# A change to a kernel

A Trainium2 kernel in raw Bass. Each change is traced through the code before it is run; then its result is given, and at the end why.

## The inputs

From the reference program:

~~~python
kernel_name = 'mk_prb_d1_jaxref_r8_49c55d'
_drawn_inputs = setup_inputs
def setup_inputs(seed: int=0):
    np.random.seed(seed)
    _w = jnp.asarray
    def _L0_attn_setup():
        import jax, jax.numpy as jnp
        import numpy as np
        D_MODEL = 256
        HEADS = 16
        HEAD_DIM = D_MODEL // HEADS
        key = jax.random.key(seed)
        k1, k2, k3 = jax.random.split(key, 3)
        B, S = (1, 256)
        x = jax.random.normal(k1, (B, S, D_MODEL), dtype=jnp.float32)
        Wqkv_w = jax.random.normal(k2, (D_MODEL + 2 * HEAD_DIM, D_MODEL), dtype=jnp.float32) * D_MODEL ** (-0.5)
        Wqkv_b = jnp.zeros((D_MODEL + 2 * HEAD_DIM,), dtype=jnp.float32)
        out_w = jax.random.normal(k3, (D_MODEL, D_MODEL), dtype=jnp.float32) * D_MODEL ** (-0.5)
        out_b = jnp.zeros((D_MODEL,), dtype=jnp.float32)
        return {'x': x, 'Wqkv_w': Wqkv_w, 'Wqkv_b': Wqkv_b, 'out_w': out_w, 'out_b': out_b}
    _L0_attn_in = _L0_attn_setup()
    def _L0_ffn_setup():
        import jax, jax.numpy as jnp
        import numpy as np
        D_MODEL = 256
        FFN_HIDDEN = 256
        N_EXPERTS = 16
        TOP_K = 4
        key = jax.random.key(seed)
        k1, k2, k3, k4, k5 = jax.random.split(key, 5)
        scale = 1.0 / np.sqrt(D_MODEL)
        x = jax.random.normal(k1, (2, 512, D_MODEL), dtype=jnp.float32)
        w_router = jax.random.normal(k2, (N_EXPERTS, D_MODEL), dtype=jnp.float32) * scale
        w_gate = jax.random.normal(k3, (N_EXPERTS, D_MODEL, FFN_HIDDEN), dtype=jnp.float32) * scale
        w_up = jax.random.normal(k4, (N_EXPERTS, D_MODEL, FFN_HIDDEN), dtype=jnp.float32) * scale
        w_down = jax.random.normal(k5, (N_EXPERTS, FFN_HIDDEN, D_MODEL), dtype=jnp.float32) * (1.0 / np.sqrt(FFN_HIDDEN))
        return {'x': x, 'w_router': w_router, 'w_gate': w_gate, 'w_up': w_up, 'w_down': w_down}
    _L0_ffn_in = _L0_ffn_setup()
    _d = {'L0_attn_x': _L0_attn_in['x'], 'L0_attn_Wqkv_w': _L0_attn_in['Wqkv_w'], 'L0_attn_Wqkv_b': _L0_attn_in['Wqkv_b'], 'L0_attn_out_w': _L0_attn_in['out_w'], 'L0_attn_out_b': _L0_attn_in['out_b'], 'L0_ffn_w_router': _L0_ffn_in['w_router'], 'L0_ffn_w_gate': _L0_ffn_in['w_gate'], 'L0_ffn_w_up': _L0_ffn_in['w_up'], 'L0_ffn_w_down': _L0_ffn_in['w_down']}
    _x0 = _d['L0_attn_x']
    _d['L0_attn_x'] = jax.random.normal(jax.random.fold_in(jax.random.key(seed), 1), (8, 256, 256), dtype=_x0.dtype)
    del _x0
    return _d
def setup_inputs(seed=0):
    import zlib
    import numpy as np
    out = dict(_drawn_inputs(seed))
    spreads = {'L0_attn_Wqkv_b': (0.0, 0.1), 'L0_attn_out_b': (0.0, 0.1)}
    factors = {}
    for name, (base, spread) in spreads.items():
        noise = np.random.default_rng([zlib.crc32(name.encode()), seed]).standard_normal(out[name].shape)
        drawn = base * np.exp(spread * noise) if base else spread * noise
        out[name] = jnp.asarray(drawn.astype(out[name].dtype))
    for name, factor in factors.items():
        out[name] = (out[name] * factor).astype(out[name].dtype)
    return out
~~~

## The kernel

This version passes the check below. Parts that the changes do not touch are left out, as marked.

~~~python
from contextlib import ExitStack
import concourse.bass as bass
from concourse import mybir
ALU = mybir.AluOpType
ACT = mybir.ActivationFunctionType
AX = mybir.AxisListType
F32 = mybir.dt.float32
F32R = mybir.dt.float32r
BF16 = mybir.dt.bfloat16
I32 = mybir.dt.int32
U32 = mybir.dt.uint32
F16 = mybir.dt.float16
P = 128
# ... lines 14 to 23 left out
def attention_and_experts(nc, x, wqkv, bqkv, wout, bout, wrouter, wgate, wup, wdown, out):
    B, S, D = x.shape
# ... lines 26 to 32 left out
    GT = 4
# ... lines 34 to 37 left out
    QC = 32
# ... lines 39 to 49 left out
    QSCALE = float(HD) ** -0.5
# ... lines 51 to 55 left out
    with ExitStack() as ctx:
# ... lines 57 to 60 left out
        bank = ctx.enter_context(nc.psum_tensor("bank", [P, 8, 512], F32))
        with nc.sbuf_tensor("early", [P, (E - 4) * KC * 2 * F], F32) as early:
            with nc.sbuf_tensor("qs_wgu", [P, 2, H, HALF], F32R) as qs_wgu:
# ... lines 64 to 88 left out
        nm = sb("nm", [P, 2, QC], F32R)
        ident = sb("ident", [P, P])
# ... lines 91 to 110 left out
        at = 0
        def choice_part(n):
            nonlocal at
            at += n
            return choice[:, at - n:at]
# ... lines 116 to 146 left out
        with nc.sbuf_tensor("qs_late", [P, 2, 2, H, HALF], F32R) as qs_late:
            pass
        late = sb("late", [P, WORK])
        qs = [qs_wgu[:], qs_late[:, 0], qs_late[:, 1]]
        def carve(region, spans, at=0):
            found = []
            for n in spans:
                found.append(region[:, at:at + n])
                at += n
            assert at <= region.shape[1]
# ... lines 157 to 169 left out
        v_xg, v_xT, v_h, v_hT = carve(late, [NU * (D + E), 2 * D, 2 * F, 2 * F], at=WORK // 2)
# ... lines 171 to 176 left out
        for home, start, n in slot_homes:
            xg += carve(home, [D + E] * n, at=start)
# ... lines 179 to 203 left out
        xT_act = sem("xT_act")
        xT_dve = sem("xT_dve")
        proj_ps = sem("proj_ps")
# ... lines 207 to 237 left out
        qs_padded = sem("qs_padded")
        p1_ps = sem("p1_ps")
# ... lines 240 to 244 left out
        m_in = [sem(f"m_in{b}") for b in range(3)]
# ... lines 246 to 282 left out
        def max_bank_free(N):
            for at in range(N - 1, -1, -1):
                if max_bank(at) == max_bank(N):
                    return at + 1
# ... lines 287 to 294 left out
        def _(sp):
            def load_x(g):
                sp.dma_start(xs[:, g * GT:(g + 1) * GT, :],
# ... lines 298 to 302 left out
            sp.dma_start(wq_nat, wqkv[0:D, :].rearrange("(m p) d -> p m d", p=P)).then_inc(w_in, 16)
            sp.dma_start(wvrk_nat[0:16, :], wqkv[D + HD:D + 2 * HD, :]).then_inc(w_in, 16)
            sp.dma_start(wvrk_nat[16:32, :], wrouter).then_inc(w_in, 16)
            sp.dma_start(wvrk_nat[32:48, :], wqkv[D:D + HD, :]).then_inc(w_in, 16)
            load_x(1)
            for m in range(KC):
                sp.dma_start(bq[:, m:m + 1], bqkv[m * P:(m + 1) * P].rearrange("(h d a) -> d h a", d=HD, a=1),
                             allow_slow_non_contiguous=True).then_inc(b_in, 16)
            sp.wait_ge(consts, 1)
            sp.dma_start(wo_nat, wout.rearrange("(m p) d -> p m d", p=P)).then_inc(wo_in, 16)
            load_x(2)
            load_x(3)
            sp.dma_start(bvrk[64:80, :], column(bqkv[D + HD:D + 2 * HD])).then_inc(b_in, 16)
            for r in range(4):
                sp.dma_start(bvrk[16 * r:16 * r + 16, :], column(bqkv[D:D + HD])).then_inc(b_in, 16)
            sp.dma_start(bo[:, :], bout.partition_broadcast(P)).then_inc(bo_in, 16)
            def load_q(b, half):
                for r in range(2):
                    sp.dma_start(qs[b % 3][32 * r:32 * r + 32, half].rearrange("p (m h) t -> p m (h t)", m=KC).bitcast(F32),
                                 q_d[2 * b + half].rearrange("m a (d h) t -> (a d) m (h t)", d=HD)
                                 ).then_inc(q_in[b % 3][half], 16)
            def zero_odd(part):
                zeros = zero_t[:].rearrange("p t e -> p (t e)")
                rows = odd_d[part * T // 2:(part + 1) * T // 2, :]
                sp.wait_ge(masks, 14)
                sp.dma_start(rows.rearrange("(u p) d -> p u d", p=P), zeros.unsqueeze(1).to_broadcast([P, NT // 2, D])
                             ).then_inc(odd_zeroed, 16)
            def store_xn(g):
                sp.wait_ge(xn_ready, GT * (g + 1))
                sp.dma_start(xn_d[g * GW:(g + 1) * GW, 0:D].rearrange("(u p) d -> p u d", p=P), xn[:, g % 2]
                             ).then_inc(xn_stored[g % 2], 16)
            def store_q(g):
                for m in range(KC):
                    sp.wait_ge(ql_ready, KC * g + m + 1)
                    for a in range(2):
                        sp.dma_start(q_d[4 * g:4 * g + 4, m, a].rearrange("b p t -> p b t"),
                                     qhl[:, g % QBUF, a, m].rearrange("p (b t) -> p b t", b=4).bitcast(F32)
                                     ).then_inc(q_stored[g], 16)
            store_xn(0)
            store_q(0)
            store_xn(1)
            sp.wait_ge(q_stored[0], 64)
            load_q(0, 0)
            load_q(0, 1)
            store_q(1)
            store_xn(2)
            load_q(1, 0)
            load_q(1, 1)
            store_q(2)
            store_xn(3)
            sp.wait_ge(q_stored[1], 64)
            load_q(2, 0)
            store_q(3)
            def load_m(b):
                sp.wait_ge(nm_ready, b + 1)
                for a in range(2):
# ... lines 359 to 364 stand in the diff
                sp.wait_ge(q_stored[g], 64)
            for b in range(B - 1):
                if b and b + 2 < B:
                    sp.wait_ge(s_ps, b * NB)
                    load_q(b + 2, 1)
                load_m(b + 1)
                if b + 3 < B:
                    sp.wait_ge(s_ps, b * NB + NU)
                    load_q(b + 3, 0)
                if b == 4:
                    sp.wait_ge(coef_ready, 2)
                    sp.dma_start(xn_d[:, D:D + E].rearrange("(t p) e -> p t e", p=P), logits).then_inc(coef_stored, 16)
                if b == 5:
                    zero_odd(1)
            for start, stop in ((0, (B - 1) * S), ((B - 1) * S, T)):
                sp.wait_ge(o_added, 2 * (stop // S))
                sp.dma_start(out_rows[start:stop, :].rearrange("(u p) d -> p u d", p=P),
                             xs[:, start // P:stop // P, :]).then_inc(base_stored, 16)
            sp.wait_ge(base_stored, 32)
            sp.wait_ge(merged, 16)
        @block.gpsimd
        def _(pool):
            const = Steps(pool, masks)
            pool.memset(bvrk[:, :], 0.0).then_inc(consts, 1)
            pool.wait_ge(consts, 1)
            for t in (ident, ident_b):
                const(pool.memset(t[:, :], 0.0))
            for t in (ident, ident_b):
# ... lines 393 to 423 left out
            def from_rows(buf):
                for half in range(2):
                    for h in range(0, H, H // 4):
                        pool.tensor_copy(qs[buf][64:96, half, h:h + H // 4].rearrange("p h (u q) -> p (h u) q", q=QC),
# ... lines 428 to 435 left out
            def copy_k(b):
                pool.wait_ge(kl_ready, b // 2 + 1)
                if b >= KBUF:
                    pool.wait_ge(s_ps, (b - KBUF + 1) * NB)
                for at, n, kt in ((0, NU + 1, 0), (NU + 1, NU, 1)):
                    keys = k_all[:, b * S + kt * P:b * S + (kt + 1) * P]
                    pool.tensor_copy(ks[0:64, b % KBUF, at:at + n], keys.unsqueeze(1).to_broadcast([64, n, P])
                                     ).then_inc(k_ready, 1)
            copy_k(0)
# ... lines 445 to 447 left out
            copy_k(1)
            copy_k(2)
# ... lines 450 to 462 left out
                pool.tensor_tensor(logits[:, ts], logits[:, ts], wide(top_w[:, ts, 0:1]), ALU.subtract
                                   ).then_inc(shifted, 1)
            def weigh_choices(part):
                ts, wide = part_of(part)
                pool.wait_ge(exped, part + 1)
                pool.wait_ge(sum_ready, part + 1)
                pool.tensor_tensor(logits[:, ts], probs[:, ts], wide(rowstat[:, ts].unsqueeze(2)), ALU.mult
                                   ).then_inc(coef_ready, 1)
            shift_logits(0)
            weigh_choices(0)
            shift_logits(1)
            copy_k(3)
            pool.wait_ge(k_ready, 8)
            weigh_choices(1)
            pool.wait_ge(coef_ready, 2)
            pool.wait_ge(slots_known, 1)
            pool.wait_ge(xn_stored[1], 32)
            for at in range(0, NT, NT // 4):
                ts = slice(at, at + NT // 4)
                pool.tensor_tensor(cells[:, ts], onehot[:, ts],
                                   probs[:, ts].unsqueeze(2).to_broadcast([P, NT // 4, TOP_K, E]), ALU.mult
                                   ).then_inc(cells_ready, 1)
            pool.wait_ge(cells_ready, 4)
            copy_k(4)
            pool.wait_ge(k_ready, 10)
# ... lines 488 to 494 stand in the diff
                    copy_k(COPIES[t])
                    pool.wait_ge(k_ready, 2 * COPIES[t] + 2)
                if t >= HOTS:
                    pool.wait_ge(list_ps, t - HOTS + 1)
                for c in range(TOP_K):
# ... lines 500 to 506 stand in the diff
            last_row = pool.to_reg(T - 1)
            def gather(j):
                if 4 <= j < 16:
                    pool.wait_ge(s_ps, NB * (B - 2) + 2 * (j - 4))
                if j == 16:
                    pool.wait_ge(s_ps, NB * B)
                if j == 27:
                    pool.wait_ge(pv_ps, 3 * B)
                if j >= RING:
                    pool.wait_ge(y_ready, j - RING + 1)
                pool.indirect_dma_start(
                    xg[j % RING], None, xn_d, bass.IndirectOffsetOnAxis(ap=get_row[:, j:j + 1], axis=0),
                    bounds_check=last_row, oob_is_err=False).then_inc(gathered[j % RING], 16)
            def send(j):
                pool.wait_ge(y_ready, j + 1)
                if j == 0:
                    pool.wait_ge(base_stored, 32)
                elif j == 1:
                    pool.wait_ge(odd_zeroed, 32)
                else:
                    pool.wait_ge(y_sent[(j - 2) % YRING], 16 * ((j - 2) // YRING + 1))
                pool.indirect_dma_start(
                    odd_d if j % 2 else out_rows, bass.IndirectOffsetOnAxis(ap=slots[:, j:j + 1], axis=0), ys[:, j % YRING, :], None,
                    bounds_check=last_row, oob_is_err=False, compute_op=ALU.add).then_inc(y_sent[j % YRING], 16)
            for j in range(RING):
                gather(j)
            have = RING
            for j in range(MT):
                send(j)
                while have < min(MT, RING + (j + 1) * 2 // 3):
                    gather(have)
                    have += 1
            for r in range(RING):
                pool.wait_ge(gathered[r], 16 * uses(r, RING))
            for r in range(YRING):
                pool.wait_ge(y_sent[r], 16 * uses(r, YRING))
            long_rows = "(r a) d -> r (a d)"
            pool.dma_start(out_rows.rearrange(long_rows, a=8), odd_d.rearrange(long_rows, a=8), accum_op=ALU.add,
                           max_dma_last_dim=8192
# ... lines 546 to 554 stand in the diff
            for c in range(KC):
                for m in range(KC):
                    last = pe.transpose(bank[:, 6, c * D + m * P:c * D + (m + 1) * P],
                                        wq_nat[:, m, c * P:(c + 1) * P], ident[:, :])
            last.then_inc(w_ps, 1)
            for c in range(KC):
                last = pe.transpose(bank[:, 5, c * 48:(c + 1) * 48], wvrk_nat[0:48, c * P:(c + 1) * P],
                                    ident[0:48, 0:48])
            last.then_inc(w_ps, 1)
            def transpose_x(g):
                if g == 1:
                    pe.wait_ge(w_act, 2)
                for u in range(GT):
                    pe.wait_ge(xn_ready, GT * g + u + 1)
                    for c in range(KC):
                        t = pe.transpose(bank[:, XT_BANK[g % 2] + c, u * P:(u + 1) * P], xn[:, g % 2, u, c * P:(c + 1) * P],
                                         ident[:, :])
                        if u == GT - 1:
                            t.then_inc(xT_ps, 1)
            def queries(b, n, rows):
                half, u, kv = block_of(n)
                return ks[0:rows, b % KBUF, kv, :], qs[b % 3][0:rows, half, :, u * QC:(u + 1) * QC]
            def scores_for_max(b, n):
                N = b * NB + n
                if N == 0:
                    pe.wait_ge(masks, 20 + 4 * KBUF)
                if n in (0, 2 * NU):
                    pe.wait_ge(k_ready, 2 * b + 1 + n // (2 * NU))
                if n % NU == 0 and n < 2 * NU:
                    pe.wait_ge(q_in[b % 3][n // NU], 32 * (b // 3 + 1))
                    pe.wait_ge(qs_padded, 8 * (b % 3) + 4 * (n // NU) + 4)
                if max_bank_free(N):
                    pe.wait_ge(max_done, max_bank_free(N))
                if N == NB + 2:
                    pe.wait_ge(vr_ready, NG)
                    pe.wait_ge(kl_ready, NG)
                k, q = queries(b, n, 96)
                pe.matmul(bank[:, max_bank(N), :], k, q, start=True, stop=True).then_inc(p1_ps, 1)
            def project_q(g, m):
                if m == 0:
                    pe.wait_ge(xT_act, g + 1)
                    pe.wait_ge(xT_dve, g + 1)
                if g:
                    pe.wait_ge(ql_ready, KC * (g - 1) + m + 1)
                for c in range(KC):
                    mm = pe.matmul(bank[:, 3 + m, :], wqT[:, c, m * P:(m + 1) * P], xnT[:, g % 2, c, :],
                                   start=(c == 0), stop=(c == KC - 1))
                mm.then_inc(proj_ps, 1)
            def project_vrk(g):
                if g:
                    pe.wait_ge(vr_ready, g)
                    pe.wait_ge(kl_ready, g)
                for c in range(KC):
                    mm = pe.matmul(bank[0:KROWS, 2, :], wvrkT[:, c, :], xnT[:, g % 2, c, :],
                                   start=(c == 0), stop=(c == KC - 1))
                mm.then_inc(proj_ps, 1)
            def transpose_vr(g):
                pe.wait_ge(vr_ready, g + 1)
                if g:
                    pe.wait_ge(vl_ready, g)
                for u in range(GT):
                    t = pe.transpose(bank[:, 5, u * 32:(u + 1) * 32], vr[:, g % 2, u * P:(u + 1) * P],
                                     ident[64:96, 64:96])
                t.then_inc(vrT_ps, 1)
            def first_scores(*blocks):
                for n in blocks:
                    scores_for_max(0, n)
            stay_busy(3)
            transpose_x(0)
            stay_busy(3)
            pe.wait_ge(w_act, 2)
            project_q(0, 0)
            project_q(0, 1)
            project_vrk(0)
            transpose_x(1)
            transpose_vr(0)
            project_q(1, 0)
# ... lines 632 to 653 stand in the diff
                    last = pe.transpose(bank[:, 6, c * D + m * P:c * D + (m + 1) * P],
# ... lines 655 to 660 stand in the diff
                    pe.wait_ge(o_added, 2 * b - 3)
                pe.transpose(bank[:, 7, 0:P], pmax[:, b % 2].rearrange("p a h u -> p (a h u)"), ident[:, :]).then_inc(nm_ps, 1)
            def scores(b, n):
                N = b * NB + n
                if n == 0:
                    pe.wait_ge(m_in[b % 3], 32 * (b // 3 + 1))
                if N >= 2:
                    pe.wait_ge(exp_done, N - 1)
                k, q = queries(b, n, 98)
                pe.matmul(bank[:, 3 + N % 2, :], k, q, start=True, stop=True).then_inc(s_ps, 1)
            def weigh_v(b, g):
                G = 3 * b + g
                half, kt = ((0, 0), (1, 0), (1, 1))[g]
                pe.wait_ge(exp_done, NU * (G + 1))
                if kt == 0 and 2 * b + half:
                    pe.wait_ge(ct_ready, 2 * b + half)
                weights = pt[:, G % 2].rearrange("p u (h j q) -> p j h u q", h=NHP, j=4)
                for j in range(4):
                    mm = pe.matmul(bank[32 * j:32 * j + 32, 5, :], v_all[:, 2 * b + kt, :], weights[:, j],
                                   start=(kt == 0), stop=(g != 1), skip_group_check=True)
                mm.then_inc(pv_ps, 1)
            def context(b, qt):
                pe.wait_ge(ct_ready, 2 * b + qt + 1)
                if (b, qt) == (0, 0):
                    pe.wait_ge(w_act, 3)
                else:
                    pe.wait_ge(ctx_ready, 2 * b + qt)
                for h in range(NHP):
                    t = pe.transpose(bank[:, 6, h * P:(h + 1) * P], ct[:, qt, h, :], ident[:, :])
                t.then_inc(c_ps, 1)
            def transpose_context(b, qt):
# ... lines 692 to 694 left out
                for c in range(KC):
                    t = pe.transpose(bank[:, 7, c * P:(c + 1) * P], ctx_n[:, qt, c * P:(c + 1) * P], ident[:, :])
# ... lines 697 to 708 left out
                                   start=(t == 0 and c == 0), stop=(t == NT - 1 and c == TOP_K - 1), skip_group_check=True)
                mm.then_inc(list_ps, 1)
            def tile_xT(j):
                pe.wait_ge(gathered[j % RING], 16 * (j // RING + 1))
                if j == 0:
                    pe.wait_ge(max_done, B * NB)
                for c in range(KC):
                    t = pe.transpose(bank[:, 0, c * P:(c + 1) * P], xg[j % RING][:, c * P:(c + 1) * P], ident[:, :])
                t.then_inc(xgT_ps, 1)
            def tile_gate_up(j):
                pe.wait_ge(xgT_ready, j + 1)
                pe.wait_ge(w_staged, j + 1)
                for f in range(2 * FC):
                    for c in range(KC):
                        mm = pe.matmul(bank[:, 2 + j % 2, f * P:(f + 1) * P], wst[j % 2][:, c, f * P:(f + 1) * P],
                                       xT[:, j % 2, c, :], start=(c == 0), stop=(c == KC - 1))
                mm.then_inc(gu_ps, 1)
            def tile_down(j):
                e = pe.value_load(tile_e[0:1, j:j + 1], min_val=0, max_val=E - 1)
                pe.wait_ge(h_ready, j + 1)
                for c in range(FC):
                    mm = pe.matmul(bank[:, 4 + j % 2, 0:D], hT[:, j % 2, c, :],
                                   wdn[:, bass.ds(e * FC + c, 1), :], start=(c == 0), stop=(c == FC - 1))
                mm.then_inc(dn_ps, 1)
            def ahead(b, s):
# ... lines 734 to 739 stand in the diff
                    scores(b, s)
                    if listed_at(b * NB + s) is not None:
                        list_rows(listed_at(b * NB + s))
                    if (b, s) == COUNT_AT:
                        count_choices()
                    if b:
                        if s == 1:
                            weigh_v(b - 1, 2)
                            transpose_context(b - 1, 0)
                        if s == 3:
                            project_out(b - 1, 0)
                        if s == 4:
                            context(b - 1, 1)
                        if s == 9:
                            transpose_context(b - 1, 1)
                        if s == 11:
                            project_out(b - 1, 1)
                    if s == 5 and b < B - 1:
                        transpose_max(b + 1)
                    if s == 5:
                        weigh_v(b, 0)
                    if s == 8:
                        context(b, 0)
                    if s == 9:
                        weigh_v(b, 1)
                    if (b, s) == (B - 1, 10):
                        tile_xT(0)
            def count_choices():
                pe.wait_ge(masks, 21 + 4 * KBUF)
                pe.wait_ge(chosen_ready, len(CHOICE_PARTS))
                pe.wait_ge(vr_ready, NG)
                pe.wait_ge(kl_ready, NG)
                flat = chosen.rearrange("p t e -> p (t e)")
                wide = (NT + 1) * E
                pe.matmul(bank[:, 2, 0:wide], below[:, :], flat, start=True, stop=False, skip_group_check=True)
                for d in range(1, NT + 1):
                    mm = pe.matmul(bank[:, 2, d * E:wide], ones_b[:, :], flat[:, 0:wide - d * E], start=False,
                                   stop=(d == NT), skip_group_check=True)
                mm.then_inc(place_ps, 1)
            pe.wait_ge(ql_ready, KC * NG)
# ... lines 780 to 786 stand in the diff
            for b in range(B):
                batch(b)
            weigh_v(B - 1, 2)
            tile_gate_up(0)
            tile_xT(1)
            context(B - 1, 1)
            transpose_context(B - 1, 0)
            pe.wait_ge(experts_in, 16 * (N_EXP - 2))
            pe.wait_ge(last_experts_in, 32)
            for j in range(1, MT):
                tile_gate_up(j)
                if j + 1 < MT:
                    tile_xT(j + 1)
                if j == 1:
                    project_out(B - 1, 0)
                if j == 2:
                    transpose_context(B - 1, 1)
                if j == 3:
                    project_out(B - 1, 1)
                tile_down(j - 1)
            tile_down(MT - 1)
        @block.scalar
        def _(act):
            def root(g):
                ts = slice(g * GT, (g + 1) * GT)
                act.wait_ge(var_ready, g + 1)
                act.activation(std0[:, ts], var_e[:, ts], ACT.Sqrt).then_inc(std_ready, 1)
            def normalise(g, first=0, last=GT):
                act.wait_ge(scaled, g + 1)
                if g >= 2:
                    act.wait_ge(xT_ps, 2 * (g - 1))
                    act.wait_ge(xn_stored[g % 2], 16 * (g // 2))
                for u in range(first, last):
                    t = g * GT + u
                    act.activation(xn[:, g % 2, u, :], xs[:, t, :], ACT.Identity, bias=shift[:, t:t + 1],
                                   scale=rstd[:, t:t + 1]).then_inc(xn_ready, 1)
# ... lines 823 to 830 left out
            def keep_xT(g):
                act.wait_ge(xT_ps, 2 * g + 1)
                if g >= 2:
                    act.wait_ge(proj_ps, 3 * (g - 1))
                act.activation(xnT[:, g % 2, 0, :], bank[:, XT_BANK[g % 2], :], ACT.Copy).then_inc(xT_act, 1)
# ... lines 836 to 839 left out
            root(0)
            act.wait_ge(w_ps, 1)
            act.activation(wqT.rearrange("p c (m d h) -> p (c m) h d", m=KC, d=HD),
                           bank[:, 6, :].rearrange("p (m h d) -> p m h d", m=KC * KC, d=HD), ACT.Copy,
                           scale=QSCALE).then_inc(w_act, 1)
            act.wait_ge(w_ps, 2)
            vrk = bank[:, 5, 0:KC * 48].rearrange("p (c e) -> p c e", c=KC)
            act.activation(wvrkT[:, :, 0:4 * HD].rearrange("p c (r d) -> p c r d", r=4),
                           vrk[:, :, 32:48].unsqueeze(2).to_broadcast([P, KC, 4, HD]), ACT.Copy)
            act.activation(wvrkT[:, :, 4 * HD:KROWS], vrk[:, :, 0:32], ACT.Copy).then_inc(w_act, 1)
            normalise(0)
            keep_xT(0)
            root(1)
            normalise(1, 0, 2)
            act.wait_ge(masks, 13)
            act.wait_ge(b_in, 16 * (KC + 5))
            act.wait_ge(bias_scaled, 1)
            def keep_vr(g):
                act.wait_ge(proj_ps, 3 * g + 3)
                if g >= 2:
                    act.wait_ge(vrT_ps, g - 1)
                act.activation(vr[:, g % 2, :], bank[64:96, 2, :], ACT.Identity, bias=bvrk[64:96, :]
                               ).then_inc(vr_ready, 1)
            def keep_kh(g):
                act.activation(k_all[:, g * GW:(g + 1) * GW], bank[0:64, 2, :], ACT.Identity, bias=bvrk[0:64, :]
                               ).then_inc(kh_ready, 1)
            def keep_vl(g):
                act.wait_ge(vrT_ps, g + 1)
                vl = bank[:, 5, 0:GT * 32].rearrange("p (u c) -> p u c", u=GT)
                act.activation(v_all[:, g * GT:(g + 1) * GT, 0:HD], vl[:, :, 0:HD], ACT.Copy)
# ... lines 870 to 896 stand in the diff
            act.wait_ge(q_stored[0], 64)
            split_q(3, 0)
            keep_vl(2)
# ... lines 900 to 912 stand in the diff
                act.wait_ge(s_ps, N + 1)
                if n % NU == 0 and G >= 2:
                    act.wait_ge(pv_ps, G - 1)
                act.activation(pt[:, G % 2, n % NU, :], bank[:, 3 + N % 2, :], ACT.Exp).then_inc(exp_done, 1)
            def keep_context(b, qt):
                act.wait_ge(pv_ps, 3 * b + 2 * qt + 1)
                if b:
                    act.wait_ge(c_ps, 2 * b + qt - 1)
                act.activation(ct[:, qt].rearrange("p h t -> p (h t)"), bank[:, 5, :], ACT.Copy).then_inc(ct_ready, 1)
            def keep_cxt(b, qt):
                act.wait_ge(t_ps, 2 * b + qt + 1)
                act.activation(cxt[:, qt].rearrange("p c t -> p (c t)"), bank[:, 7, 0:D], ACT.Copy
                               ).then_inc(cxt_ready, 1)
            def load_experts(b, which):
                src = (wgate, wup, wdown)[which][bass.ds(b * (E // B), E // B)].rearrange("e (c p) f -> p (e c) f", p=P)
                rows = bass.ds(b * (E // B * KC), E // B * KC)
                if (b, which) == (0, 0):
                    for g in range(NG):
                        act.wait_ge(q_stored[g], 64)
                    for r in range(2):
                        act.wait_ge(xn_stored[r], 16 * NG // 2)
                if b == HOT_E // (E // B) and which == 0:
                    act.wait_ge(list_ps, NT)
                if b >= B - 2:
                    if which == 2:
# ... lines 938 to 943 left out
            def write_rows(t):
                act.wait_ge(hot_j_ready, t + 1)
                act.activation(hot_j[:, t % HOTS], hot_j[:, t % HOTS], ACT.Copy, scale=row_no[:, t:t + 1]
                               ).then_inc(rows_written, 1)
            steps = [(0, 7), (0, 9)] + [(b, s) for b in range(1, 4) for s in (4, 6, 8)] + [(4, 3)]
            LOADS = {at: (i // 3, i % 3) for i, at in enumerate(steps)}
# ... lines 950 to 1011 left out
        def _(dve):
# ... lines 1013 to 1023 left out
            def scale(g):
                ts = slice(g * GT, (g + 1) * GT)
                dve.wait_ge(std_ready, g + 1)
                ln(dve.reciprocal(rstd[:, ts], std0[:, ts]))
                ln(dve.tensor_tensor(rstd[:, ts], rstd[:, ts], var_e[:, ts], ALU.mult))
                ln(dve.tensor_tensor(rstd[:, ts], rstd[:, ts], std0[:, ts], ALU.add))
                ln(dve.tensor_scalar(rstd[:, ts], rstd[:, ts], 0.5, None, ALU.mult))
                ln(dve.reciprocal(rstd[:, ts], rstd[:, ts]))
                dve.scalar_tensor_tensor(out=shift[:, ts], in0=mv[:, ts, 0], scalar=-1.0, in1=rstd[:, ts],
                                         op0=ALU.mult, op1=ALU.mult).then_inc(scaled, 1)
            def keep_xT(g):
                dve.wait_ge(xT_ps, 2 * g + 2)
                if g >= 2:
                    dve.wait_ge(proj_ps, 3 * (g - 1))
                dve.tensor_copy(xnT[:, g % 2, 1, :], bank[:, XT_BANK[g % 2] + 1, :]).then_inc(xT_dve, 1)
            measure(0)
            scale(0)
            measure(1)
            keep_xT(0)
            scale(1)
# ... lines 1044 to 1080 left out
            def sum_tops(part):
                ts = slice(*part_of(part))
                dve.wait_ge(tops_exped, part + 1)
                rt(dve.tensor_reduce(rowstat[:, ts], top_x[:, ts], AX.X, ALU.add))
                dve.reciprocal(rowstat[:, ts], rowstat[:, ts]).then_inc(sum_ready, 1)
            mx = Steps(dve, dve_mx)
            def row_max(b, n):
                N = b * NB + n
                half, u, kv = block_of(n)
                dve.wait_ge(p1_ps, N + 1)
                found = pmax1[:, :, u] if kv > NU else pmax[:, b % 2, half, :, u]
                dve.tensor_reduce(found, bank[:, max_bank(N), :].rearrange("p (h q) -> p h q", h=H), AX.X, ALU.max,
                                  apply_transpose=True).then_inc(max_done, 1)
            def keep_ql(g, m):
                dve.wait_ge(qh_ready, KC * g + m + 1)
                dve.scalar_tensor_tensor(out=qhl[:, g % QBUF, 1, m, :], in0=bank[:, 3 + m, :],
                                         scalar=bq_s[:, m:m + 1], in1=qhl[:, g % QBUF, 0, m, :].bitcast(F32),
                                         op0=ALU.add, op1=ALU.subtract).then_inc(ql_ready, 1)
            def keep_kl(g):
                dve.wait_ge(kh_ready, g + 1)
                cols = slice(g * GW, (g + 1) * GW)
                dve.scalar_tensor_tensor(out=k_all[32:64, cols], in0=bank[32:64, 2, :], scalar=bvrk[32:64, :],
                                         in1=k_all[32:64, cols].bitcast(F32), op0=ALU.add, op1=ALU.subtract
                                         ).then_inc(kl_ready, 1)
            def first_maxima(*blocks):
# ... lines 1106 to 1135 stand in the diff
            def tile_counts():
                dve.wait_ge(place_ps, 1)
                rt(dve.tensor_scalar(ntile_i[:, :], count, float(P - 1), None, ALU.add))
                rt(dve.tensor_scalar(ntile_i[:, :], ntile_i[:, :], P.bit_length() - 1, None,
                                     ALU.logical_shift_right))
                rt(dve.tensor_copy(scan_e[:, 0, PADE:], ntile_i[:, :]))
            def first_rows(part):
                for at in range(2 * part, 2 * part + 2):
                    esrc, step = at % 2, 1 << at
                    rt(dve.tensor_tensor(scan_e[:, 1 - esrc, PADE:], scan_e[:, esrc, PADE:],
                                         scan_e[:, esrc, PADE - step:PADE + E - step], ALU.add))
                if part == 1:
                    rt(dve.tensor_tensor(first_row[:, :], end, ntile_i[:, :], ALU.subtract))
            def expert_slots():
                dve.wait_ge(exped, len(CHOICE_PARTS))
                dve.wait_ge(coef_ready, len(CHOICE_PARTS))
                rt(dve.tensor_scalar(first_row[:, :], first_row[:, :], float(P), None, ALU.mult))
                dve.tensor_tensor(probs, bank[:, 2, 0:NT * E].rearrange("p (t e) -> p t e", t=NT),
                                  first_row[:].unsqueeze(1).to_broadcast([P, NT, E]), ALU.add).then_inc(slots_known, 1)
            def add_slots(part):
                ts = slice(part * NT // 2, (part + 1) * NT // 2)
                dve.wait_ge(cells_ready, 2 * part + 2)
                rt(dve.tensor_reduce(slot_f[:, ts].rearrange("p t k -> p (t k)"),
                                     cells[:, ts].rearrange("p t k e -> p (t k) e"), AX.X, ALU.add))
            def slot_numbers():
# ... lines 1161 to 1174 left out
            def split_max(b):
                dve.wait_ge(nm_ps, b + 1)
                if b:
                    dve.wait_ge(m_in[(b - 1) % 3], 32 * ((b - 1) // 3 + 1))
                mx(dve.tensor_reduce(nm_f[:, :], bank[:, 7, 0:P].rearrange("p (g q) -> p q g", q=QC), AX.X, ALU.max,
                                     negate=True))
                mx(dve.tensor_copy(nm[:, 0, :], nm_f[:, :]))
                dve.tensor_tensor(nm[:, 1, :], nm_f[:, :], nm[:, 0, :].bitcast(F32), ALU.subtract).then_inc(nm_ready, 1)
# ... lines 1183 to 1248 left out
            def batch(b):
                for s in range(NB):
# ... lines 1251 to 1253 left out
                        split_max(b + 1)
                    n = b * NB + s + MAX_AHEAD
                    if n < B * NB:
                        row_max(n // NB, n % NB)
                    if s == 3 and b < B - 1:
                        join_max(b + 1)
                    if b < 3:
                        route(b, s)
                    if b == 6 and s == 7:
                        tile_ends()
                    if b == 6 and s == 8:
                        tile_experts()
                    if b == 5 and s == 9:
                        dve.wait_ge(list_ps, NT)
                        rt(dve.tensor_scalar(slots[:, :], bank[:, 2, 0:MT], -1.0, None, ALU.add))
                        rt(dve.tensor_scalar(slots[:, :], slots[:, :], 2 * T - 1, None, ALU.bitwise_and))
                        dve.tensor_scalar(get_row[:, :], slots[:, :], T - 1, None, ALU.bitwise_and
                                          ).then_inc(rows_ready, 1)
                    if b:
                        if s == 4:
                            add_out(b - 1, 0)
                        if s == 6:
                            normalise_context(b - 1, 1)
                        if s == 11:
                            add_out(b - 1, 1)
# ... lines 1279 to 1284 stand in the diff
            for b in range(B):
                batch(b)
            dve.wait_ge(tile_e_ready, 1)
            def tile_xT(j):
                dve.wait_ge(xgT_ps, j + 1)
                dve.tensor_copy(xT[:, j % 2].rearrange("p c t -> p (c t)"), bank[:, 0, 0:D]).then_inc(xgT_ready, 1)
            def tile_h(j):
                dve.wait_ge(silu_ready, j + 1)
                dve.tensor_tensor(hT[:, j % 2].rearrange("p c t -> p (c t)"), hh[:, j % 2, :], bank[:, 2 + j % 2, F:2 * F],
                                  ALU.mult).then_inc(h_ready, 1)
            def tile_y(j):
                e = dve.value_load(tile_e[0:1, j:j + 1], min_val=0, max_val=E - 1)
                dve.wait_ge(dn_ps, j + 1)
                if j >= YRING:
                    dve.wait_ge(y_sent[j % YRING], 16 * (j // YRING))
                dve.tensor_scalar(ys[:, j % YRING, :], bank[:, 4 + j % 2, 0:D], xg[j % RING][:, bass.ds(e + D, 1)], None,
                                  ALU.mult).then_inc(y_ready, 1)
            tile_xT(0)
            for j in range(MT):
                if j + 1 < MT:
                    tile_xT(j + 1)
                if j == 0:
                    normalise_context(B - 1, 1)
                tile_h(j)
                if j == 1:
# ... lines 1310 to 1335 left out
~~~

## The check

Each version is built for the chip and then run in the instruction-level simulator with its race detector on. The run must end, and the outputs must be finite and agree with the reference within bounds. A version can fail by a data race, a semaphore race, a deadlock, NaN or inf, wrong values, a read of memory that it has not written, or a refusal by the build. The simulator fills memory that was never written with NaN and refuses most reads of bytes that still belong to an earlier tile. The race detector takes semaphore waits and drains, with what follows from them, as order. Queue order serves between TensorE's matmuls and transposes, except in the row-tile case below; on another engine it does not order a compute instruction's write after an earlier compute instruction's read, whatever the distance. It also counts as data races, when nothing orders them, two engines on one PSUM bank and 32-partition quadrant, reads included; two matmuls from different row tiles of one tiling mode into one bank and quadrant; and two Pool instructions in which different Q7 cores both read or both write the same 16 partitions, the cores being counted from each operand's start partition. A wait on an engine's compute instruction covers its earlier compute instructions. Most reads of SBUF or PSUM bytes last written under another tensor's name are refused, padding included.

## Change 1, to the kernel above

~~~diff
--- before.py
+++ after.py
@@ -359,6 +359,9 @@
                     sp.dma_start(qs[b % 3][96 + a:97 + a].rearrange("o e h t -> o (e h t)").bitcast(F32),
                                  nm[:, a, :].bitcast(F32)).then_inc(m_in[b % 3], 16)
             sp.wait_ge(nm_ready, 1)
+            sp.dma_start(qs[0][97:98].rearrange("o e h t -> o (e h t)").bitcast(F32),
+                         nm[:, 1, :].bitcast(F32)).then_inc(m_in[0], 16)
+            sp.wait_ge(m_in[0], 32)
             load_q(2, 1)
             zero_odd(0)
             for g in range(2, NG):
@@ -488,7 +491,7 @@
             pool.wait_ge(route_ready, 1)
             pool.tensor_copy(slot_pf[:], slot_p[:]).then_inc(slots_cast, 1)
             pool.wait_ge(slots_cast, 1)
-            COPIES = {2: 5, 11: 6}
+            COPIES = {2: 5, 8: 6, 14: 7}
             for t in range(NT):
                 if t in COPIES:
                     pool.wait_ge(hot_p_ready, TOP_K * t)
@@ -500,7 +503,6 @@
                     pool.tensor_scalar(hot_p[:, t % HOTS, c], iota_p[:], slot_pf[:, t, c:c + 1], None, ALU.is_equal
                                        ).then_inc(hot_p_ready, 1)
             pool.wait_ge(hot_p_ready, TOP_K * NT)
-            copy_k(7)
             pool.wait_ge(k_ready, 2 * B)
             pool.wait_ge(coef_stored, 16)
             pool.wait_ge(rows_ready, 1)
@@ -546,9 +548,9 @@
                            ).then_inc(merged, 16)
         @block.tensor
         def _(pe):
-            def stay_busy(n):
+            def stay_busy(n, at=4):
                 for _ in range(n):
-                    pe.matmul(bank[:, 4, 0:P], ident[:, :], ident[:, :], start=True, stop=True)
+                    pe.matmul(bank[:, at, 0:P], ident[:, :], ident[:, :], start=True, stop=True)
             pe.wait_ge(masks, 4)
             stay_busy(7)
             pe.wait_ge(w_in, 16 * N_W)
@@ -632,22 +634,24 @@
             project_q(1, 1)
             transpose_x(2)
             project_vrk(1)
+            first_scores(0)
             project_q(2, 0)
             transpose_vr(1)
-            first_scores(0, 1)
+            first_scores(1)
             project_q(2, 1)
+            first_scores(2)
             transpose_x(3)
-            first_scores(2, 3)
+            first_scores(3)
             project_vrk(2)
             first_scores(4)
             project_q(3, 0)
             first_scores(5)
             transpose_vr(2)
+            first_scores(6)
             project_q(3, 1)
-            first_scores(6, 7)
+            first_scores(7, 8)
             project_vrk(3)
-            first_scores(8, 9)
-            transpose_vr(3)
+            first_scores(9)
             pe.wait_ge(wo_in, 16)
             for c in range(KC):
                 for m in range(KC):
@@ -655,6 +659,7 @@
                                         wo_nat[:, m, c * P:(c + 1) * P], ident[:, :])
             last.then_inc(w_ps, 1)
             first_scores(10, 11)
+            transpose_vr(3)
             def transpose_max(b):
                 pe.wait_ge(max_joined, b + 1)
                 if b >= 2:
@@ -734,6 +739,8 @@
                 n = b * NB + s + MAX_AHEAD
                 if n < B * NB:
                     scores_for_max(n // NB, n % NB)
+                    if b == 0:
+                        stay_busy(1, 2)
             def batch(b):
                 for s in range(NB):
                     ahead(b, s)
@@ -780,7 +787,7 @@
             for n in range(MAX_AHEAD - NB):
                 scores_for_max(1, n)
                 stay_busy(1)
-                if n == 1:
+                if n == 0:
                     transpose_max(0)
             pe.wait_ge(vl_ready, NG)
             pe.wait_ge(ql_ready, KC * NG)
@@ -870,27 +877,27 @@
                 act.activation(logits[:, g * GT:(g + 1) * GT, :], vl[:, :, HD:HD + E], ACT.Copy
                                ).then_inc(vl_ready, 1)
             split_q(0, 0)
+            root(2)
             normalise(1, 2, 3)
             split_q(0, 1)
             normalise(1, 3, 4)
-            root(2)
             keep_vr(0)
             keep_xT(1)
             keep_kh(0)
             keep_vl(0)
             normalise(2, 0, 2)
             split_q(1, 0)
+            root(3)
             normalise(2, 2, 4)
             split_q(1, 1)
-            root(3)
             keep_xT(2)
+            normalise(3, 0, 2)
             keep_vr(1)
             keep_kh(1)
             split_q(2, 0)
             keep_vl(1)
-            normalise(3, 0, 3)
+            normalise(3, 2, 4)
             split_q(2, 1)
-            normalise(3, 3, 4)
             keep_xT(3)
             keep_vr(2)
             keep_kh(2)
@@ -900,13 +907,12 @@
             split_q(3, 1)
             keep_vr(3)
             keep_kh(3)
-            keep_vl(3)
             act.wait_ge(w_ps, 3)
             act.activation(woT[:].rearrange("p c e -> p (c e)"), bank[:, 6, :], ACT.Copy).then_inc(w_act, 1)
             act.wait_ge(nm_ready, 1)
-            for a in range(2):
-                act.dma_start(qs[0][96 + a:97 + a].rearrange("o e h t -> o (e h t)").bitcast(F32),
-                              nm[:, a, :].bitcast(F32)).then_inc(m_in[0], 16)
+            act.dma_start(qs[0][96:97].rearrange("o e h t -> o (e h t)").bitcast(F32),
+                          nm[:, 0, :].bitcast(F32)).then_inc(m_in[0], 16)
+            keep_vl(3)
             def exp_scores(b, n):
                 N = b * NB + n
                 G = N // NU
@@ -1106,30 +1112,28 @@
                 for n in blocks:
                     row_max(0, n)
             keep_ql(0, 0)
+            scale(2)
             keep_ql(0, 1)
-            scale(2)
             keep_xT(1)
             keep_kl(0)
             measure(3)
             keep_ql(1, 0)
+            scale(3)
+            keep_xT(2)
             keep_ql(1, 1)
-            keep_xT(2)
-            scale(3)
+            first_maxima(0)
             keep_kl(1)
-            first_maxima(0)
             keep_ql(2, 0)
-            first_maxima(1)
+            first_maxima(1, 2)
             keep_ql(2, 1)
-            first_maxima(2)
             keep_xT(3)
             first_maxima(3, 4)
             keep_kl(2)
             first_maxima(5)
             keep_ql(3, 0)
+            first_maxima(6)
             keep_ql(3, 1)
-            first_maxima(6, 7)
-            keep_kl(3)
-            first_maxima(8, 9, 10, 11)
+            first_maxima(7, 8, 9, 10, 11)
             scanned_e = scan_e[:, (E.bit_length() - 1) % 2]
             count = bank[:, 2, NT * E:NT * E + E]
             end = scanned_e[:, PADE:]
@@ -1279,6 +1283,7 @@
                     if s == 10:
                         normalise_context(b, 0)
             join_max(0)
+            keep_kl(3)
             split_max(0)
             for n in range(MAX_AHEAD - NB):
                 row_max(1, n)
~~~

### Trace

1. The hunks, in order.
- SP queue: after `sp.wait_ge(nm_ready, 1)`, a DMA of `nm[:, 1, :]` into row 97 of `qs[0]`, 16 on `m_in[0]`, then a wait for 32.
- Pool: `COPIES` becomes `{2: 5, 8: 6, 14: 7}`, and the trailing `copy_k(7)` goes. It touches `ks`, `k_ready` and `s_ps`.
- PE: `stay_busy` takes a bank, default 4.
- PE prologue: `first_scores(0)` moves ahead of `project_q(2, 0)`, the other first blocks are respaced, and `transpose_vr(3)` comes after blocks 10 and 11. It touches `max_bank` banks and banks 2 to 7.
- PE `ahead`: `stay_busy(1, 2)` writes bank 2 in batch 0.
- PE: `transpose_max(0)` at n == 0 (bank 7).
- ACT: `root`, `normalise` and `split_q` are reordered; `keep_vl(3)` follows one remaining DMA of row 96.
- DVE: `scale`, `keep_xT` and `keep_ql` are reordered, and `first_maxima` too; `keep_kl(3)` follows `join_max(0)`.

2. Can `m_in[0]` be met by mixed increments? ACT adds 16 for row 96 and SP adds 16 for row 97. Both waits, on SP and in `scores(0, 0)`, ask for 32, which needs both DMAs in full. The next increments to `m_in[0]` come from `load_m(3)` on SP, after `sp.wait_ge(m_in[0], 32)`. The `nm` halves are written before `nm_ready` 1, and both queues wait for that. The rows 96 and 97 are disjoint. Closed by the new wait.

3. Can `copy_k(7)` at t = 14 deadlock? It waits `s_ps >= (8 - KBUF) * NB`, while PE may reach `list_rows(14)` and need `hot_p`. NB is 12 (12 first blocks, 3 groups of NU = 4). With three buffers the three copies would want `s_ps` at 36, 48 and 60 for t = 2, 8, 14, that is, two blocks per t. `listed_at` and `KBUF` are left out, so this stays unsettled; the spacing looks consistent. `k_ready` still ends at 16, which `pool.wait_ge(k_ready, 2 * B)` wants.

4. Which banks do the prologue's users have? `project_q` has 3 and 4, `project_vrk` 2, `transpose_vr` 5, the weight transposes 5 and 6, `stay_busy` 4. `transpose_x(0)` writes the pair `XT_BANK[0]`, `XT_BANK[0] + 1` before PE waits on `w_act`, so that pair avoids 5 and 6, and it must not share 2, 3 or 4 with the projections and `stay_busy(3)` that follow it while its own results are being copied. The only adjacent pair left is 0 and 1. `transpose_x(1)` waits `w_act` 2, which fits 6 and 7. So `transpose_x(2)` fills banks 0 and 1, and `transpose_x(3)` fills 6 and 7.

5. Where does max block 0 go? The `max_bank` body is left out, but in the version before the change block 0 was issued just before `project_q(2, 1)` (bank 4), `transpose_x(3)` (6, 7), `project_vrk(2)` (2) and `transpose_vr(2)` (5). `transpose_x(3)` waits only for `xn_ready`, whose DVE source `scale(3)` precedes `first_maxima(0)`, so 6 and 7 would have been overwritten unread. `project_q(2, 1)` waits `ql_ready` 4, set by `keep_ql(1, 1)`, also ahead of `first_maxima(0)`, so bank 4 is out. Bank 3 is written by `project_q(2, 0)` before it and still has to be read by `keep_ql(2, 0)`, with no such wait in `scores_for_max(0, 0)`. Bank 2 holds `project_vrk(1)`'s result, whose `keep_kl(1)` reader is not waited for. Bank 5 still has `transpose_vr(1)`'s output for `keep_vl(1)`. What is left is 0 or 1. That agrees with `tile_xT(0)` waiting for `max_done, B * NB` before using bank 0.

6. What ordered block 0 behind the readers of `transpose_x(2)`? The readers are ACT's `keep_xT(2)`, `act.activation(xnT[:, g % 2, 0, :], bank[:, XT_BANK[g % 2], :], ACT.Copy)` on bank 0, and DVE's `tensor_copy` of bank 1. They raise `xT_act` and `xT_dve` to 3. Before the change `project_q(2, 0)` came first, with `pe.wait_ge(xT_act, g + 1)` and `pe.wait_ge(xT_dve, g + 1)`. Now the PE order is `transpose_x(2)`, `project_vrk(1)`, `first_scores(0)`, `project_q(2, 0)`, so the wait for 3 comes after the write.

7. Does another wait stand in? `project_vrk(1)` waits `vr_ready` 1 and `kl_ready` 1; ACT's `keep_vr(0)` and DVE's `keep_kl(0)` both precede `keep_xT(2)` in their queues. `max_bank_free(0)` runs over an empty range and returns 0. `k_ready` 1 comes from `copy_k(0)`, which waits `kl_ready` 1. `q_in[0][0]` 32 comes from SP after `store_q(0)` (`ql_ready` 2), `store_xn(1)` (`xn_ready` 8) and `q_stored[0]` 64; ACT finishes `normalise(1)` and `split_q(0, 1)` well before `keep_xT(2)`, which now follows `split_q(1, 1)`. On DVE, `keep_xT(2)` follows `keep_ql(1, 0)`, i.e. `ql_ready` 3, more than the 2 waited for. `masks` and `qs_padded` come from Pool lines partly left out; what shows of them is constants and padding of rows 64 to 96, with nothing naming `xT_act` or `xT_dve`.
So the matmul of block 0, `bank[:, max_bank(N), :]`, writes a whole bank while the copy out of that bank may be pending or running. The Trainium skill's PSUM page says two engines on the same bank and quadrant at once raise a collision, and that the hardware does not arbitrate. PE's own queue order covers the transpose and the matmul, not the reader on ACT or DVE.

8. The remaining places. `stay_busy(1, 2)` writes bank 2 after each ahead block in batch 0. `if N == NB + 2` waits for `vr_ready` and `kl_ready` NG, which come from early readers of bank 2, so bank 2 appears to join the max rotation at N = 14. If a block from MAX_AHEAD to MAX_AHEAD + 11 uses it, the filler clobbers scores that `row_max` still has to read. The rotation is left out, so this is a second, open candidate.

9. Is there a prologue cycle? `transpose_vr(3)` needs `vr_ready` 4 and `vl_ready` 3, both issued by ACT before its `nm_ready` wait. `transpose_max(0)` at n == 0 needs `max_joined` 1; `join_max(0)` precedes `keep_kl(3)`, and `kl_ready` NG is wanted only at N = 14, after DVE has run it. `keep_vl(3)` after `nm_ready` is needed only by `pe.wait_ge(vl_ready, NG)` past the loop. No cycle there. Bank 6 for `wo` and bank 7 for `transpose_max(0)` follow `project_q(3, 0)`, which waits both `xT` counts at 4.

10. Weighing. The block 0 matmul against `keep_xT(2)` lacks order on every schedule and comes early in the run, before the bank 2 filler or the `copy_k(7)` question is reached. The forecast is a data race on PSUM bank 0 or 1, between `first_scores(0)` and the copy of `transpose_x(2)`. The remaining doubt is the unseen `max_bank` table and the Pool lines behind `qs_padded`.

Verdict before the run: it fails with a data race (chance of passing: 14 in 100).

### Result

The version failed with a data race.

~~~text
PsumBankConflict: PSUM bank conflict (core 0): PE WRITE(bank) and the earlier Activation READ(bank) both use PSUM bank 0, partitions 0-31, and nothing orders them: the earlier instruction is Activation instruction #30 and engine PE is only synchronized with Activation instructions through #28.
Prior Instruction I-5280 : ACT Activation wait:S[proj_ps]>=3 out=[dt.float32@early_set+6144:[[12288, 128], [1, 512]]] in=[dt.float32@bank_set:[[4096, 128], [1, 512]], 0, 1, 0] func=ActivationFunctionType.Copy  update:S[xT_act]++1
Current Instruction I-964 :  PE Matmult wait:S[qs_padded]>=4 out=[dt.float32@bank_set:[[4096, 128], [1, 512]]] in=[dt.float32r@qs_wgu_set:[[4096, 96], [128, 16], [1, 32]], dt.float32r@ks_set:[[3456, 96], [1, 128]]] start_tensor_calc=True stop_tensor_calc=True tile_size=(128, 128) tile_position=(0, 0)  update:S[p1_ps]++1
~~~

## Trying a fix

Step 6 found this fault. In bank 0, I-964 is block 0's matmul, and I-5280 is `keep_xT(2)`, Activation #30, beyond the #28 that PE has covered. The repair must supply `xT_act` 3 before `first_scores(0)`; block 1 already follows the waits in `project_q(2, 0)`.

~~~diff
--- before.py
+++ after.py
@@ -635,4 +635,5 @@
             transpose_x(2)
             project_vrk(1)
+            pe.wait_ge(xT_act, 3)
             first_scores(0)
             project_q(2, 0)
~~~

`xT_act` reaches 3 only when the copy out of bank 0 completes, so block 0 follows it. `keep_xT(2)` needs only `transpose_x(2)` and projections already issued, and `project_q(2, 0)` asked for the same count right afterwards, so no cycle is expected. Two risks remain behind the first fault: `stay_busy(1, 2)` may meet a max block in bank 2, and `copy_k(7)` at t = 14 may wait too early. Both rest on left-out lines. Chance of passing: 62 in 100.

The patched version passed the check.

The run confirms that one wait cures the race; the patched version was not run on a chip. Block 0 gives up its overlap with `keep_xT(2)`. Neither risk named over left-out lines showed; the filler and `copy_k(7)` were not tested alone.

## Why change 1 failed

The deciding rule, from the check and the Trainium skill's PSUM page, is that two engines may not use one bank and quadrant unordered. Before the change, `pe.wait_ge(xT_act, g + 1)` and `pe.wait_ge(xT_dve, g + 1)` in `project_q(2, 0)` held PE back. By that page a chip does not arbitrate: overlap raises `PSUM_COLLISION` and corrupts reads, and an early matmul would overwrite the data to be copied.

The trace in hindsight. The forecast was right, by the real cause: steps 6 and 7 decided it, after step 5's elimination put block 0 in bank 0 or 1. The message names bank 0.

Step 9 is false in "`kl_ready` NG is wanted only at N = 14": `count_choices` also waits for it, and `copy_k(6)` and `copy_k(7)` wait for `b // 2 + 1` = 4. Its claim that `keep_vl(3)` is needed only by `pe.wait_ge(vl_ready, NG)` is unsupported: `keep_vl` also writes `logits`, which Pool later reads in `pool.tensor_tensor(logits[:, ts], logits[:, ts], ...)`, and part of the routing code is left out. Its verdict of no cycle stands, since the patched version passes.

Step 3 guessed three buffers; the stride 3456 = 3 × 9 × 128 in the message bears that out. Step 2 counts two waits for 32 on `m_in[0]`; `split_max(1)` on DVE is a third, which the two DMAs meet as well.

Step 4 gives a false reason for banks 2 and 3: `project_q(0, 0)` waits for both copies of `transpose_x(0)`, so the projections do not run while these are pending. Of the users it names, `stay_busy(3)` on bank 4 does. What rules out bank 2 is `project_vrk(1)`, issued after `transpose_x(2)` with no wait for its copies, so the pair 0 and 1 stands.

Steps 4, 5 and 8 rested on the left-out bank tables. The open doubts on `copy_k(7)` and the bank 2 filler are settled for the check: the patched version keeps both and passes.

To carry over. When a matmul is moved earlier in the PE queue, list the waits of the instructions it overtakes and find which of them kept it off its PSUM bank while an ACT or DVE access there was pending.
